# A change to a kernel

A Trainium2 kernel in raw Bass for eight cores. Each change is traced through the code before it is run; then its result is given, and at the end why.

## The reference

~~~python
import numpy as np
import jax
import jax.numpy as jnp
def _softmax(x, axis=-1):
    return jax.nn.softmax(x, axis=axis)
def _gelu(x):
    return jax.nn.gelu(x, approximate=True)
def _silu(x):
    return jax.nn.silu(x)
def _sigmoid(x):
    return jax.nn.sigmoid(x)
def _layernorm(x, axis=-1, eps=1e-05):
    m = jnp.mean(x, axis=axis, keepdims=True)
    v = jnp.var(x, axis=axis, keepdims=True)
    return (x - m) / jnp.sqrt(v + eps)
def _scatter_add(tgt, idx, src, axis=0):
    return tgt.at[idx].add(src)
def _segment_sum(src, seg, n):
    return jax.ops.segment_sum(src, seg, n)
kernel_name = 'mk_rec_standalone_d1_rec_r8_0b0195'
def setup_inputs(seed: int=0):
    np.random.seed(seed)
    _w = jnp.asarray
    def _rec_inputs():
        import jax
        import jax.numpy as jnp
        _rk = jax.random.key(seed)
        r_inputs = -0.000849101 + 1.0004 * jax.random.normal(jax.random.fold_in(_rk, 1), (512, 39, 16), jnp.float32)
        return r_inputs
    r_inputs = _rec_inputs()
    def _L0_rec_setup():
        import jax, jax.numpy as jnp
        import numpy as np
        B, F0, D = (256, 39, 16)
        CROSS = [128, 128, 128]
        key = jax.random.key(seed)
        k0, k1, k2, k3 = jax.random.split(key, 4)
        inputs = jax.random.normal(k0, (B, F0, D), dtype=jnp.float32)
        f0 = jax.random.normal(k1, (F0 * F0, CROSS[0]), dtype=jnp.float32) * 0.05
        f1 = jax.random.normal(k2, (CROSS[0] * F0, CROSS[1]), dtype=jnp.float32) * 0.05
        f2 = jax.random.normal(k3, (CROSS[1] * F0, CROSS[2]), dtype=jnp.float32) * 0.05
        return {'inputs': inputs, 'f0': f0, 'f1': f1, 'f2': f2}
    _L0_rec_all = _L0_rec_setup()
    _L0_rec_in = {k: v for k, v in _L0_rec_all.items() if k in ('f0', 'f1', 'f2')}
    del _L0_rec_all
    return {'r_inputs': r_inputs, 'L0_rec_f0': _L0_rec_in['f0'], 'L0_rec_f1': _L0_rec_in['f1'], 'L0_rec_f2': _L0_rec_in['f2']}
def reference(r_inputs, L0_rec_f0, L0_rec_f1, L0_rec_f2):
    import jax
    import jax.numpy as jnp
    def _L0_rec_ref(inputs, f0, f1, f2):
        import jax, jax.numpy as jnp
        import numpy as np
        B, F0, D = (256, 39, 16)
        CROSS = [128, 128, 128]
        filters = [f0, f1, f2]
        x0 = inputs
        xk = inputs
        outs = []
        for W in filters:
            b, f, d = x0.shape
            g = xk.shape[1]
            z = jnp.einsum('bfd,bgd->bfgd', x0, xk).reshape(b, f * g, d)
            cur = jnp.einsum('bpd,pm->bmd', z, W)
            outs.append(cur)
            xk = cur
        result = jnp.concatenate(outs, axis=1)
        return jnp.sum(result, axis=-1)
    y = _L0_rec_ref(r_inputs, L0_rec_f0, L0_rec_f1, L0_rec_f2)
    return y
_drawn_inputs = setup_inputs
def setup_inputs(seed=0):
    import zlib
    import numpy as np
    out = dict(_drawn_inputs(seed))
    spreads = {}
    factors = {}
    for name, (base, spread) in spreads.items():
        noise = np.random.default_rng([zlib.crc32(name.encode()), seed]).standard_normal(out[name].shape)
        drawn = base * np.exp(spread * noise) if base else spread * noise
        out[name] = jnp.asarray(drawn.astype(out[name].dtype))
    for name, factor in factors.items():
        out[name] = (out[name] * factor).astype(out[name].dtype)
    return out
~~~

## The kernel

This version passes the check below.

~~~python
from contextlib import ExitStack
import concourse.bass as bass
from concourse import mybir
ALU = mybir.AluOpType
ACT = mybir.ActivationFunctionType
F32 = mybir.dt.float32
F32R = mybir.dt.float32r
BF16 = mybir.dt.bfloat16
U8 = mybir.dt.uint8
AX_X = mybir.AxisListType.X
NCORES = 8
BATCH, F, D, M = 512, 39, 16, 128
B = BATCH // NCORES
N = B * D
P = 128
FULL = 6
PT = FULL + 1
RES = FULL
RES_ROW = 32
RES_TERMS = 3
RES_PAIRS = F * (F + 1) // 2 - FULL * P
RES_ROWS = (RES_TERMS - 1) * RES_ROW + RES_PAIRS
BW = N // 2
NB = N // BW
HEADS = 4
HW = N // HEADS
REST_ROW = 64
ROWS_HL = REST_ROW + F
SEL = (PT + 1) * P // 4
SEL_FIRST = 2
AT_FIRST = SEL_FIRST * P // 4
W0_PARTS = [(0, 1), (1, 2), (2, 4), (4, 7)]
TILE = 128
TILES = N // TILE
BT = TILE // D
F1 = F + 1
GF = 4
PIECES = [(f, min(GF, F - f)) for f in range(0, F, GF)]
NG = len(PIECES)
HALF = GF * M // 2
S_PARTS = [[(0, F1)]] * (TILES - 1) + [[(0, 8), (8, F1)]]
CHAINS = 2
KINDS = ["svsvsvsvvv"] * (TILES - 1) + ["ssvsvsvvvv"]
STEPS = [(j, i) for j in range(TILES) for i in range(NG)]
V_STEPS = [(j, i) for j, i in STEPS if KINDS[j][i] == "v"]
S_STEPS = [(j, i) for j, i in STEPS if KINDS[j][i] != "v"]
V_AT = {step: k for k, step in enumerate(V_STEPS)}
S_AT = {step: k for k, step in enumerate(S_STEPS)}
V_OF = [[i for i in range(NG) if KINDS[j][i] == "v"] for j in range(TILES)]
S_OF = [[i for i in range(NG) if KINDS[j][i] == "s"] for j in range(TILES)]
V_OPS = [sum(PIECES[i][1] for _, i in V_STEPS[:k]) for k in range(len(V_STEPS) + 1)]
RING = 3
W2_LOADS = [(i, min(i + 2, NG)) for i in range(0, NG, 2)]
WARM, WARM_GAP, WARM_COLS = 37, 6, 128
SHIFT_ORDER = [-1, 0, 1, 2, RES, 3, 4, 5]
L1_ORDER = [0, 1, 2, 3, 4, RES, 5]
SHIFTED = [(k, t) for k in range(NB) for t in SHIFT_ORDER]
SHIFT_AT = {item: u for u, item in enumerate(SHIFTED)}
AHEAD = 3
TWO_SHIFTS = [(0, 0), (0, 5)]
SEL_PARTS = [(-1, 0), (0, 1), (2, 4)]
SEL_BY_DVE = (1, 2)
SEL_BY_ACT = (4, PT)
SYM_AFTER = [[], [0], [1, 2]]
SPLIT = [(0, -1), (0, 0)]
X_PARTS = [(0, AT_FIRST + BW), (AT_FIRST + BW, SEL + N)]
X1L_AT = {(1, 1): 1}
Y1_AT = {(2, 1): 1}
SUM_AT = {(j + 1, 6): j for j in range(TILES - 2)}
STORE_AT = {(j + 1, 9): j for j in range(TILES - 2)}
QUADS = 4
QUAD_F = [[10, 10, 10, 9], [8, 9, 11, 11]]
QUAD_OF = [[quad for r in range(max(counts)) for quad in range(QUADS) if r < counts[quad]] for counts in QUAD_F]
BH = B // 2
ADDS = [[(g, g - 1) for g in range(1, len(groups))] for groups in S_OF]
A_TILES = [j for j in range(TILES) if "a" in KINDS[j]]
S_MAX = [max(len(groups) for groups in S_OF[i::2]) for i in range(2)]
def added_at(j, g):
    return max(k + 1 for k, add in enumerate(ADDS[j]) if g in add)
def rows_of(t):
    return RES_ROWS if t == RES else P
def pairs():
    four = [RES_PAIRS + 1 + (F - RES_PAIRS) * i // 11 for i in range(11)]
    partners = [[(f + s) % F for s in range(F // 2 + 1)] for f in range(F)]
    spare = [1 if f < RES_PAIRS else 0 if f in four else 2 for f in range(F)]
    for v in four:
        need = 4
        for s in range(F // 2, 0, -1):
            u = (v - s) % F
            if need and spare[u] and v in partners[u]:
                partners[u].remove(v)
                partners[v].append(u)
                spare[u] -= 1
                need -= 1
    left = [partners[f].pop() for f in range(RES_PAIRS)]
    base = [r % RES_ROW if r < RES_TERMS * RES_ROW and r % RES_ROW < RES_PAIRS else None for r in range(P)]
    others = [f for f in range(RES_PAIRS, F) for _ in range(4 if f in four else 3)]
    base = [others.pop(0) if f is None else f for f in base]
    chunks = [[partners[f].pop(0) for f in base] for _ in range(FULL)]
    copies = [left[r % RES_ROW] if r % RES_ROW < RES_PAIRS else None for r in range(RES_ROWS)]
    return base, chunks + [copies]
def cin(nc, xrows, xcols, xdiag, w0, w1, w2, y12t, y3):
    with ExitStack() as ctx:
        def sb(name, shape, dt=F32):
            return ctx.enter_context(nc.sbuf_tensor(name, shape, dt))
        def ps(name):
            return ctx.enter_context(nc.psum_tensor(name, [P, GF * M], F32))
        def sem(name):
            return ctx.enter_context(nc.semaphore(name))
        xrow = sb("xrow", [F, SEL + N])
        xhl = sb("xhl", [ROWS_HL, N], F32R)
        sel = sb("sel", [ROWS_HL, PT + 1, P], F32R)
        base = sb("base", [P, N])
        z = sb("z", [P, FULL, N])
        zres = sb("zres", [RES_ROWS, N], F32R)
        w0pair = sb("w0pair", [P, PT, 2, M])
        w0sym = sb("w0sym", [P, PT, M])
        w0res = sb("w0res", [RES_ROWS, M], F32R)
        w1raw = sb("w1raw", [P, F * M])
        w2raw = sb("w2raw", [P, F * M])
        w1h = sb("w1h", [P, F * M], F32R)
        w1l = sb("w1l", [P, F * M], F32R)
        x1h = sb("x1h", [P, N], F32R)
        x1l = sb("x1l", [P, N], F32R)
        xcol = sb("xcol", [P, TILES * F])
        acc = [sb(f"acc{i}", [P, CHAINS * M]) for i in range(2)]
        prod = [[sb(f"prod{i}_{g}", [P, GF * M]) for g in range(S_MAX[i])] for i in range(2)]
        first_group = sb("first_group", [P, GF * M])
        q = sb("q", [P, M])
        x2 = [sb(f"x2{i}", [P, M]) for i in range(2)]
        xd = sb("xd", [P, TILES * BT * F1])
        S = sb("S", [P, F1, B])
        y1 = sb("y1", [P, B])
        y3s = sb("y3s", [BH, 2, M])
        zeros = sb("zeros", [P, WARM_COLS], BF16)
        table = sb("table", [1, 8], BF16)
        vbank = [ps(f"vbank{i}") for i in range(RING)]
        sbank = [ps(f"sbank{i}") for i in range(RING)]
        l1bank = ps("l1bank")
        Sbank = ps("Sbank")
        Sbanks = [[l1bank if j in (0, 2) else Sbank, sbank[1]] for j in range(TILES)]
        y3bank = [l1bank, vbank[0]]
        l1out = [l1bank[:, :], Sbank[:, :]]
        shift_banks = [vbank[0], sbank[0], vbank[1], sbank[1], vbank[2], sbank[2]]
        zeros_ready = sem("zeros_ready")
        table_ready = sem("table_ready")
        x_loaded = [sem(f"x_loaded{i}") for i in range(len(X_PARTS))]
        gap_ready = sem("gap_ready")
        head_ready = sem("head_ready")
        rest_ready = sem("rest_ready")
        sel_ready = sem("sel_ready")
        sel_act_ready = sem("sel_act_ready")
        sel_dve_ready = sem("sel_dve_ready")
        half_full = sem("half_full")
        shift_full = sem("shift_full")
        base_ready = sem("base_ready")
        w0_loaded = [sem(f"w0_loaded{i}") for i in range(len(W0_PARTS))]
        w1_loaded = [sem(f"w1_loaded{i}") for i in range(NG)]
        w2_loaded = [sem(f"w2_loaded{i}") for i in range(len(W2_LOADS))]
        xcol_loaded = sem("xcol_loaded")
        xd_loaded = sem("xd_loaded")
        w0sym_ready = sem("w0sym_ready")
        w0res_ready = sem("w0res_ready")
        res_full = sem("res_full")
        res_head_ready = sem("res_head_ready")
        res_ready = sem("res_ready")
        z_ready = sem("z_ready")
        l1_done = sem("l1_done")
        x1h_ready = sem("x1h_ready")
        x1l_ready = sem("x1l_ready")
        l1_free = sem("l1_free")
        w1h_ready = sem("w1h_ready")
        w1l_ready = sem("w1l_ready")
        v_full = sem("v_full")
        v_ops = sem("v_ops")
        s_full = sem("s_full")
        s_done = sem("s_done")
        first_sum_ready = sem("first_sum_ready")
        fold_ready = sem("fold_ready")
        last_x2_ready = sem("last_x2_ready")
        adds_done = [sem(f"adds_done{j}") for j in range(TILES)]
        q_ready = sem("q_ready")
        x2_ready = sem("x2_ready")
        S_full = sem("S_full")
        S_stored = sem("S_stored")
        y3_full = [sem(f"y3_full{quad}") for quad in range(QUADS)]
        y3_first = sem("y3_first")
        y3_summed = sem("y3_summed")
        y_stored = sem("y_stored")
        def cols(f, n):
            return slice(f * M, (f + n) * M)
        def S_in(j, part):
            f0, f1 = S_PARTS[j][part]
            return Sbanks[j][part][:, 0:BT * (f1 - f0)].rearrange("p (b f) -> p f b", f=f1 - f0)
        def load_w1(engine, i):
            f, n = PIECES[i]
            engine.dma_start(w1raw[:, cols(f, n)], w1[:, cols(f, n)]).then_inc(w1_loaded[i], 16)
        def shift_bank(k, t):
            return shift_banks[SHIFT_AT[k, t] % len(shift_banks)]
        def split_bank(t, half):
            return (Sbank if t == 0 else l1bank) if half else shift_bank(0, t)
        def cols_of(k):
            return slice(k * BW, (k + 1) * BW)
        def x_in(c0, c1):
            at = AT_FIRST if c1 <= BW else SEL
            return xrow[:, at + c0:at + c1]
        def sel_in(t0, t1):
            at = 0 if t1 < SEL_FIRST else BW
            c0, c1 = (t0 + 1) * P // 4, (t1 + 1) * P // 4
            return xrow[:, at + c0:at + c1].bitcast(U8).rearrange("p (t r) -> p t r", r=P)
        def sel_out(row, t0, t1):
            return sel[row:row + F, t0 + 1:t1 + 1, :]
        block = ctx.enter_context(nc.Block())
        @block.sync
        def _(sp):
            c0, c1 = X_PARTS[0]
            sp.dma_start(xrow[:, c0:c1], xrows[:, c0:c1]).then_inc(x_loaded[0], 16)
            for part, (t0, t1) in enumerate(W0_PARTS):
                sp.dma_start(w0pair[:, t0:t1, :, :], w0[:, t0:t1, :, :]).then_inc(w0_loaded[part], 16)
            for i in range(NG):
                load_w1(sp, i)
            sp.dma_start(xcol[:, :], xcols[:, :]).then_inc(xcol_loaded, 16)
            sp.dma_start(xd[:, :], xdiag[:, :]).then_inc(xd_loaded, 16)
            for part, (i0, i1) in enumerate(W2_LOADS):
                at = slice(PIECES[i0][0] * M, sum(PIECES[i1 - 1]) * M)
                sp.dma_start(w2raw[:, at], w2[:, at]).then_inc(w2_loaded[part], 16)
            sp.wait_ge(l1_free, NB)
            sp.dma_start(y12t[0:M, :], y1[:, :]).then_inc(y_stored, 16)
            sp.wait_ge(y3_summed, QUADS - 1)
            sp.dma_start(y3[0:BH, :], y3s[:, 0, :]).then_inc(y_stored, 16)
            sp.wait_ge(S_stored, TILES - 1 + len(S_PARTS[-1]))
            sp.dma_start(y12t[M:2 * M, :], S[:, F, :]).then_inc(y_stored, 16)
            sp.wait_ge(y3_summed, 2 * (QUADS - 1))
            sp.dma_start(y3[BH:B, :], y3s[:, 1, :]).then_inc(y_stored, 16)
            sp.wait_ge(y_stored, 4 * 16)
        @block.tensor
        def _(pe):
            def shift(k, t):
                u = SHIFT_AT[k, t]
                if (k, t) in SPLIT:
                    pe.wait_ge(sel_ready, 2 * (SPLIT.index((k, t)) + 1))
                    for half in range(2):
                        at = slice(half * HW, (half + 1) * HW)
                        if t < 0:
                            pe.wait_ge(rest_ready, half + 1)
                        pe.matmul(split_bank(t, half)[:, at], sel[:, t + 1, :], xhl[:, at],
                                  start=True, stop=True).then_inc(shift_full if half else half_full, 1)
                    return
                if t < 0:
                    pe.wait_ge(rest_ready, (k + 1) * HEADS // NB)
                if k == 0 and t in [a for a, _ in SEL_PARTS]:
                    pe.wait_ge(sel_ready, 2 * ([a for a, _ in SEL_PARTS].index(t) + 1))
                if (k, t) == (0, SEL_BY_DVE[0]):
                    pe.wait_ge(sel_dve_ready, 2)
                if (k, t) == (0, RES):
                    pe.wait_ge(sel_act_ready, 2)
                if u >= len(shift_banks):
                    was = SHIFTED[u - len(shift_banks)]
                    if was[1] < 0:
                        pe.wait_ge(base_ready, was[0] + 2)
                    elif was[1] == RES:
                        pe.wait_ge(res_ready, was[0] + 1)
                    else:
                        pe.wait_ge(z_ready, was[0] * FULL + was[1] + 1)
                r = rows_of(max(t, 0))
                pe.matmul(shift_bank(k, t)[0:r, :], sel[:, t + 1, 0:r], xhl[:, cols_of(k)],
                          start=True, stop=True).then_inc(shift_full, 1)
            def layer1(k, t):
                if k == 0 and t in [a for a, _ in W0_PARTS]:
                    pe.wait_ge(w0sym_ready, [a for a, _ in W0_PARTS].index(t) + 1)
                if t == RES:
                    if k == 0:
                        pe.wait_ge(w0res_ready, 2)
                    pe.wait_ge(res_ready, k + 1)
                    pe.matmul(l1out[k], w0res[:, :], zres[:, cols_of(k)], start=False, stop=False)
                    return
                pe.wait_ge(z_ready, k * FULL + t + 1)
                mm = pe.matmul(l1out[k], w0sym[:, t, :], z[:, t, cols_of(k)],
                               start=(t == L1_ORDER[0]), stop=(t == L1_ORDER[-1]))
                if t == L1_ORDER[-1]:
                    mm.then_inc(l1_done, 1)
            def scores(j, i):
                f, n = PIECES[i]
                if KINDS[j][i] == "v":
                    k, bank, full = V_AT[j, i], vbank, v_full
                else:
                    k, bank, full = S_AT[j, i], sbank, s_full
                if j == 0:
                    pe.wait_ge(w1l_ready, i + 1)
                if i == 0 and j * TILE % BW == 0:
                    pe.wait_ge(x1l_ready, j * TILE // BW + 1)
                if k >= RING and KINDS[j][i] == "v":
                    pe.wait_ge(v_ops, V_OPS[k - RING + 1])
                elif k >= RING:
                    pe.wait_ge(s_done, k - RING + 1)
                out = bank[k % RING][:, 0:n * M]
                at = slice(j * TILE, (j + 1) * TILE)
                h, l = x1h[:, at], x1l[:, at]
                wh, wl = w1h[:, cols(f, n)], w1l[:, cols(f, n)]
                if i % 2 == 0:
                    pe.matmul(out, h, wh, start=True, stop=False)
                    pe.matmul(out, h, wl, start=False, stop=False)
                    pe.matmul(out, l, wh, start=False, stop=True).then_inc(full, 1)
                else:
                    pe.matmul(out, l, wh, start=True, stop=False)
                    pe.matmul(out, h, wh, start=False, stop=False)
                    pe.matmul(out, h, wl, start=False, stop=True).then_inc(full, 1)
            def sum_d(j):
                if j == TILES - 1:
                    pe.wait_ge(last_x2_ready, 1)
                else:
                    pe.wait_ge(x2_ready, j + 1)
                if j == 0:
                    pe.wait_ge(xd_loaded, 16)
                if j < 2:
                    pe.wait_ge(l1_free, j + 1)
                else:
                    pe.wait_ge(S_stored, j - 1 if j < 4 else j)
                x = xd[:, j * BT * F1:(j + 1) * BT * F1].rearrange("p (b f) -> p b f", f=F1)
                for part, (f0, f1) in enumerate(S_PARTS[j]):
                    pe.matmul(Sbanks[j][part][:, 0:BT * (f1 - f0)], x2[j % 2][:, :], x[:, :, f0:f1],
                              start=True, stop=True).then_inc(S_full, 1)
            def keep_warm(bank, n):
                for _ in range(n):
                    pe.matmul(bank[:, 0:WARM_COLS], zeros[:, 0:P], zeros[:, :], start=True, stop=True)
            def fields_to_y3(half):
                for part in range(len(W2_LOADS)):
                    pe.wait_ge(w2_loaded[part], 16)
                for f in range(F):
                    if half == 0 and f == 0:
                        pe.wait_ge(S_stored, TILES // 2)
                    if half == 1 and f in [f0 for f0, _ in S_PARTS[-1]]:
                        pe.wait_ge(S_stored, TILES + [f0 for f0, _ in S_PARTS[-1]].index(f))
                    quad = QUAD_OF[half][f]
                    last = f == F - 1 - QUAD_OF[half][::-1].index(quad)
                    mm = pe.matmul(y3bank[half][BH * quad:BH * (quad + 1), 0:M], S[:, f, half * BH:(half + 1) * BH],
                                   w2raw[:, cols(f, 1)], start=(f < QUADS), stop=last)
                    if last:
                        mm.then_inc(y3_full[quad], 1)
            pe.wait_ge(zeros_ready, 1)
            keep_warm(vbank[0], WARM)
            for item in SHIFTED[:AHEAD]:
                shift(*item)
            keep_warm(vbank[2], WARM_GAP)
            todo = SHIFTED[AHEAD:]
            for k in range(NB):
                for t in L1_ORDER:
                    layer1(k, t)
                    for _ in range(2 if (k, t) in TWO_SHIFTS else 1):
                        if todo:
                            shift(*todo.pop(0))
            for j, i in STEPS:
                scores(j, i)
                if (j, i) in SUM_AT:
                    sum_d(SUM_AT[j, i])
            sum_d(TILES - 2)
            fields_to_y3(0)
            pe.wait_ge(s_done, len(S_STEPS))
            sum_d(TILES - 1)
            fields_to_y3(1)
        @block.scalar
        def _(act):
            def head_w1(i):
                f, n = PIECES[i]
                act.wait_ge(w1_loaded[i], 16)
                act.activation(w1h[:, cols(f, n)], w1raw[:, cols(f, n)], ACT.Copy).then_inc(w1h_ready, 1)
            def head_x(part):
                at = slice(part * HW, (part + 1) * HW)
                act.activation(xhl[0:F, at], x_in(at.start, at.stop), ACT.Copy).then_inc(head_ready, 1)
            def copy_half_base(half):
                at = slice(half * HW, (half + 1) * HW)
                act.wait_ge(shift_full if half else half_full, 1)
                act.activation(base[:, at], split_bank(-1, half)[:, at], ACT.Copy).then_inc(base_ready, 1)
            def copy_base(k):
                act.wait_ge(shift_full, SHIFT_AT[k, -1] + 1)
                act.activation(base[:, cols_of(k)], shift_bank(k, -1)[:, :], ACT.Copy).then_inc(base_ready, 1)
            def head_res(k):
                act.wait_ge(res_full, k + 1)
                act.activation(zres[:, cols_of(k)], shift_bank(k, RES)[0:RES_ROWS, :], ACT.Copy).then_inc(res_head_ready, 1)
            def head_x1(k):
                act.wait_ge(l1_done, k + 1)
                act.activation(x1h[:, cols_of(k)], l1out[k], ACT.Copy).then_inc(x1h_ready, 1)
            def store_S(j):
                for part, (f0, f1) in enumerate(S_PARTS[j]):
                    act.wait_ge(S_full, j + part + 1)
                    act.activation(S[:, f0:f1, j * BT:(j + 1) * BT], S_in(j, part), ACT.Copy).then_inc(S_stored, 1)
            def first_y3(half):
                act.wait_ge(y3_full[0], half + 1)
                act.activation(y3s[:, half, :], y3bank[half][0:BH, 0:M], ACT.Copy).then_inc(y3_first, 1)
            def wait_until_free(j, g):
                if j >= 2 and g == len(S_OF[j - 2]) - 1:
                    act.wait_ge(x2_ready, j - 1)
                elif j >= 2 and g < len(S_OF[j - 2]):
                    act.wait_ge(adds_done[j - 2], added_at(j - 2, g))
            def scale(j, i):
                k = S_AT[j, i]
                f, n = PIECES[i]
                if KINDS[j][i] == "a":
                    if A_TILES.index(j):
                        act.wait_ge(first_sum_ready, A_TILES.index(j))
                    out = first_group
                else:
                    g = S_OF[j].index(i)
                    out = prod[j % 2][g]
                    wait_until_free(j, g)
                act.wait_ge(s_full, k + 1)
                for e in range(n):
                    op = act.activation(out[:, e * M:(e + 1) * M], sbank[k % RING][:, e * M:(e + 1) * M],
                                        ACT.Copy, scale=xcol[:, j * F + f + e:j * F + f + e + 1])
                op.then_inc(s_done, 1)
            c0, c1 = X_PARTS[1]
            act.dma_start(xrow[:, c0:c1], xrows[:, c0:c1]).then_inc(x_loaded[1], 16)
            act.wait_ge(zeros_ready, 1)
            act.activation(table[:, :], zeros[0:1, 0:8], ACT.Copy).then_inc(table_ready, 1)
            act.wait_ge(gap_ready, 1)
            act.wait_ge(x_loaded[0], 16)
            head_x(0)
            head_x(1)
            act.wait_ge(gap_ready, 2)
            act.wait_ge(x_loaded[1], 16)
            act.activation(sel_out(0, *SEL_BY_ACT), sel_in(*SEL_BY_ACT), ACT.Copy).then_inc(sel_act_ready, 1)
            copy_half_base(0)
            copy_half_base(1)
            act.activation(sel_out(REST_ROW, *SEL_BY_ACT), sel_in(*SEL_BY_ACT), ACT.Copy).then_inc(sel_act_ready, 1)
            act.wait_ge(x_loaded[1], 16)
            head_x(2)
            head_x(3)
            head_w1(0)
            head_res(0)
            head_w1(1)
            head_w1(2)
            copy_base(1)
            for i in range(3, 6):
                head_w1(i)
            head_x1(0)
            head_res(1)
            for i in range(6, NG):
                head_w1(i)
            head_x1(1)
            act.wait_ge(xcol_loaded, 16)
            for j, i in STEPS:
                if KINDS[j][i] != "v":
                    scale(j, i)
                if (j, i) in STORE_AT:
                    store_S(STORE_AT[j, i])
            store_S(TILES - 2)
            first_y3(0)
            store_S(TILES - 1)
            first_y3(1)
        @block.vector
        def _(dve):
            def rest_x(part):
                at = slice(part * HW, (part + 1) * HW)
                dve.wait_ge(head_ready, part + 1)
                dve.tensor_tensor(xhl[REST_ROW:ROWS_HL, at], x_in(at.start, at.stop), xhl[0:F, at].bitcast(F32),
                                  ALU.subtract).then_inc(rest_ready, 1)
            def products(k, t):
                r = rows_of(t)
                if k and t == 0:
                    dve.wait_ge(base_ready, 3)
                dve.wait_ge(shift_full, SHIFT_AT[k, t] + 1)
                dve.tensor_tensor(z[0:r, t, cols_of(k)], shift_bank(k, t)[0:r, :], base[0:r, cols_of(k)],
                                  ALU.mult).then_inc(z_ready, 1)
            def half_product(half):
                at = slice(half * HW, (half + 1) * HW)
                dve.wait_ge(base_ready, half + 1)
                if half:
                    dve.wait_ge(shift_full, SHIFT_AT[0, 0] + 1)
                else:
                    dve.wait_ge(half_full, 2)
                op = dve.tensor_tensor(z[:, 0, at], split_bank(0, half)[:, at], base[:, at], ALU.mult)
                if half:
                    op.then_inc(z_ready, 1)
            def res_product(k):
                dve.wait_ge(shift_full, SHIFT_AT[k, RES] + 1)
                bank = shift_bank(k, RES)[0:RES_ROWS, :]
                dve.tensor_tensor(bank, bank, base[0:RES_ROWS, cols_of(k)], ALU.mult).then_inc(res_full, 1)
            def res_rest(k):
                dve.wait_ge(res_head_ready, k + 1)
                out = zres[RES_ROW:RES_ROW + RES_PAIRS, cols_of(k)]
                dve.tensor_tensor(out, shift_bank(k, RES)[RES_ROW:RES_ROW + RES_PAIRS, :], out.bitcast(F32),
                                  ALU.subtract).then_inc(res_ready, 1)
            def rest_x1(k):
                dve.wait_ge(x1h_ready, k + 1)
                dve.tensor_tensor(x1l[:, cols_of(k)], l1out[k], x1h[:, cols_of(k)].bitcast(F32),
                                  ALU.subtract).then_inc(x1l_ready, 1)
            def sum_y1(k):
                at = slice(k * BW // D, (k + 1) * BW // D)
                dve.tensor_reduce(y1[:, at], l1out[k].rearrange("p (b d) -> p b d", d=D),
                                  AX_X, ALU.add).then_inc(l1_free, 1)
            def sum_y3(half):
                for quad in range(1, QUADS):
                    dve.wait_ge(y3_full[quad], half + 1)
                    if quad == 1:
                        dve.wait_ge(y3_first, half + 1)
                    else:
                        dve.wait_ge(y3_summed, half * (QUADS - 1) + quad - 1)
                    dve.tensor_tensor(y3s[:, half, :], y3bank[half][BH * quad:BH * (quad + 1), 0:M], y3s[:, half, :],
                                      ALU.add).then_inc(y3_summed, 1)
            def scale_and_sum(j, i):
                k = V_AT[j, i]
                f, n = PIECES[i]
                if i == V_OF[j][0] and j >= 2:
                    dve.wait_ge(x2_ready, j - 1)
                if i == V_OF[j][0] and j in A_TILES:
                    dve.wait_ge(s_done, S_AT[j, KINDS[j].index("a")] + 1)
                    dve.tensor_tensor(acc[j % 2][:, :], first_group[:, 0:HALF], first_group[:, HALF:2 * HALF],
                                      ALU.add).then_inc(first_sum_ready, 1)
                dve.wait_ge(v_full, k + 1)
                for e in range(n):
                    a = acc[j % 2][:, e % CHAINS * M:(e % CHAINS + 1) * M]
                    x = xcol[:, j * F + f + e:j * F + f + e + 1]
                    src = vbank[k % RING][:, e * M:(e + 1) * M]
                    if i == V_OF[j][0] and e < CHAINS and j not in A_TILES:
                        op = dve.tensor_scalar(a, src, x, None, ALU.mult)
                    else:
                        if i == V_OF[j][0] and e < CHAINS:
                            dve.wait_ge(first_sum_ready, A_TILES.index(j) + 1)
                        else:
                            dve.wait_ge(v_ops, V_OPS[k] + e + 1 - CHAINS)
                        op = dve.scalar_tensor_tensor(a, src, x, a, ALU.mult, ALU.add)
                    op.then_inc(v_ops, 1)
            def fold_last():
                j = TILES - 1
                dve.wait_ge(v_ops, V_OPS[V_AT[j, V_OF[j][-1]] + 1])
                dve.wait_ge(S_full, j - 1)
                dve.tensor_tensor(x2[j % 2][:, :], acc[j % 2][:, 0:M], acc[j % 2][:, M:2 * M],
                                  ALU.add).then_inc(fold_ready, 1)
                dve.wait_ge(fold_ready, 1)
                dve.wait_ge(q_ready, 1)
                dve.tensor_tensor(x2[j % 2][:, :], x2[j % 2][:, :], q[:, :], ALU.add).then_inc(last_x2_ready, 1)
            dve.memset(xhl[F // 32 * 32:REST_ROW, :].bitcast(F32), 0.0).then_inc(gap_ready, 1)
            dve.memset(sel[F // 32 * 32:REST_ROW, :, :].bitcast(F32), 0.0).then_inc(gap_ready, 1)
            dve.wait_ge(x_loaded[0], 16)
            rest_x(0)
            rest_x(1)
            dve.wait_ge(gap_ready, 2)
            dve.wait_ge(x_loaded[1], 16)
            dve.tensor_copy(sel_out(0, *SEL_BY_DVE), sel_in(*SEL_BY_DVE)).then_inc(sel_dve_ready, 1)
            dve.tensor_copy(sel_out(REST_ROW, *SEL_BY_DVE), sel_in(*SEL_BY_DVE)).then_inc(sel_dve_ready, 1)
            half_product(0)
            half_product(1)
            products(0, 1)
            products(0, 2)
            res_product(0)
            products(0, 3)
            products(0, 4)
            res_rest(0)
            products(0, 5)
            for t in range(3):
                products(1, t)
            res_product(1)
            products(1, 3)
            res_rest(1)
            products(1, 4)
            products(1, 5)
            rest_x1(0)
            sum_y1(0)
            dve.wait_ge(xcol_loaded, 16)
            for j, i in STEPS:
                if KINDS[j][i] == "v":
                    scale_and_sum(j, i)
                if (j, i) in X1L_AT:
                    rest_x1(X1L_AT[j, i])
                if (j, i) in Y1_AT:
                    sum_y1(Y1_AT[j, i])
            fold_last()
            sum_y3(0)
            sum_y3(1)
        @block.gpsimd
        def _(pool):
            def symmetrise(part):
                t0, t1 = W0_PARTS[part]
                pool.wait_ge(w0_loaded[part], 16)
                pool.tensor_tensor(w0sym[:, t0:t1, :], w0pair[:, t0:t1, 0, :], w0pair[:, t0:t1, 1, :],
                                   ALU.add).then_inc(w0sym_ready, 1)
            def rest_w1(i):
                f, n = PIECES[i]
                pool.wait_ge(w1h_ready, i + 1)
                pool.tensor_tensor(w1l[:, cols(f, n)], w1raw[:, cols(f, n)], w1h[:, cols(f, n)].bitcast(F32),
                                   ALU.subtract).then_inc(w1l_ready, 1)
            def add(j, k):
                into, other = ADDS[j][k]
                pool.wait_ge(s_done, S_AT[j, S_OF[j][into]] + 1)
                if k:
                    pool.wait_ge(adds_done[j], k)
                p, o = prod[j % 2][into], prod[j % 2][other]
                pool.tensor_tensor(p[:, :], o[:, :], p[:, :], ALU.add).then_inc(adds_done[j], 1)
            def fold(j):
                adds = ADDS[j]
                p = prod[j % 2][adds[-1][0]]
                pool.wait_ge(adds_done[j], len(adds))
                pool.tensor_tensor(p[:, 0:HALF], p[:, 0:HALF], p[:, HALF:2 * HALF], ALU.add).then_inc(adds_done[j], 1)
                pool.wait_ge(adds_done[j], len(adds) + 1)
                if j == TILES - 1:
                    pool.tensor_tensor(q[:, :], p[:, 0:M], p[:, M:2 * M], ALU.add).then_inc(q_ready, 1)
                    return
                pool.wait_ge(v_ops, V_OPS[V_AT[j, V_OF[j][-1]] + 1])
                pool.tensor_tensor(p[:, 0:HALF], p[:, 0:HALF], acc[j % 2][:, :], ALU.add).then_inc(adds_done[j], 1)
                if j >= 2:
                    pool.wait_ge(S_full, j - 1)
                pool.wait_ge(adds_done[j], len(adds) + 2)
                pool.tensor_tensor(x2[j % 2][:, :], p[:, 0:M], p[:, M:2 * M], ALU.add).then_inc(x2_ready, 1)
            pool.memset(zeros[:, :], 0.0).then_inc(zeros_ready, 1)
            pool.wait_ge(gap_ready, 2)
            pool.wait_ge(x_loaded[0], 16)
            pool.wait_ge(zeros_ready, 1)
            for part, (t0, t1) in enumerate(SEL_PARTS):
                if t1 >= SEL_FIRST:
                    pool.wait_ge(x_loaded[1], 16)
                if part:
                    pool.wait_ge(sel_ready, 2 * part)
                if part > 1 and SYM_AFTER[part - 1]:
                    pool.wait_ge(w0sym_ready, 1)
                pool.tensor_copy(sel_out(0, t0, t1), sel_in(t0, t1)).then_inc(sel_ready, 1)
                pool.wait_ge(sel_ready, 2 * part + 1)
                pool.tensor_copy(sel_out(REST_ROW, t0, t1), sel_in(t0, t1)).then_inc(sel_ready, 1)
                if part:
                    pool.wait_ge(sel_ready, 2 * part + 2)
                    for k in SYM_AFTER[part]:
                        symmetrise(k)
            pool.wait_ge(x_loaded[1], 16)
            pool.wait_ge(head_ready, HEADS)
            pool.wait_ge(w0sym_ready, len(W0_PARTS) - 1)
            pool.tensor_tensor(xhl[REST_ROW:ROWS_HL, BW:N], x_in(BW, N), xhl[0:F, BW:N].bitcast(F32),
                               ALU.subtract).then_inc(rest_ready, HEADS // NB)
            pool.wait_ge(rest_ready, HEADS)
            symmetrise(len(W0_PARTS) - 1)
            pool.wait_ge(w0sym_ready, len(W0_PARTS))
            last = RES_ROWS - RES_PAIRS
            pool.tensor_copy(w0res[:, :], w0sym[0:RES_ROWS, RES, :]).then_inc(w0res_ready, 1)
            pool.wait_ge(w0res_ready, 1)
            pool.tensor_tensor(w0res[last:RES_ROWS, :], w0sym[last:RES_ROWS, RES, :], w0res[last:RES_ROWS, :].bitcast(F32),
                               ALU.subtract).then_inc(w0res_ready, 1)
            pool.wait_ge(w0res_ready, 2)
            for i in range(NG):
                rest_w1(i)
            for j in range(TILES):
                for k in range(len(ADDS[j])):
                    add(j, k)
                fold(j)
_INS = ["xrows", "xcols", "xdiag", "w0", "w1", "w2"]
def kernel(r_inputs, L0_rec_f0, L0_rec_f1, L0_rec_f2):
    import numpy as np
    import concourse.bacc as bacc
    from concourse.bass_utils import run_bass_kernel_spmd
    x_all = np.asarray(r_inputs)
    f0 = np.asarray(L0_rec_f0).reshape(F, F, M)
    w0 = np.zeros((2, PT, P, M), f0.dtype)
    base, chunks = pairs()
    selects = np.zeros((F, PT + 1, P), np.uint8)
    selects[base, 0, np.arange(P)] = 1
    for t, partners in enumerate(chunks):
        for r, (f, g) in enumerate(zip(base, partners)):
            if g is None:
                continue
            selects[g, t + 1, r] = 1
            w0[0, t, r] = f0[f, g]
            if f != g:
                w0[1, t, r] = f0[g, f]
    w0 = w0.transpose(2, 1, 0, 3)
    selects = selects.reshape(F, -1).view(f0.dtype)
    w1, w2 = (np.asarray(w).reshape(F, M, M).transpose(1, 0, 2).reshape(M, F * M) for w in (L0_rec_f1, L0_rec_f2))
    in_maps = []
    for core in range(NCORES):
        x = x_all[core * B:(core + 1) * B]
        rows = x.transpose(1, 0, 2).reshape(F, N)
        tiles = x.transpose(0, 2, 1).reshape(TILES, TILE, F)
        xcols = tiles.transpose(1, 0, 2).reshape(TILE, -1)
        diag = np.zeros((TILE, TILES, BT, F1), x.dtype)
        for b in range(BT):
            diag[b * D:(b + 1) * D, :, b, :F] = tiles[:, b * D:(b + 1) * D, :].transpose(1, 0, 2)
            diag[b * D:(b + 1) * D, :, b, F] = 1
        xrows = np.concatenate([selects[:, :AT_FIRST], rows[:, :BW], selects[:, AT_FIRST:], rows[:, BW:]], axis=1)
        arrays = (xrows, xcols, diag.reshape(TILE, -1), w0, w1, w2)
        in_maps.append({n: np.ascontiguousarray(a) for n, a in zip(_INS, arrays)})
    nc = bacc.Bacc("TRN2", target_bir_lowering=False)
    args = [nc.dram_tensor(n, a.shape, F32, kind="ExternalInput").ap() for n, a in in_maps[0].items()]
    y12t = nc.dram_tensor("y12t", (2 * M, B), F32, kind="ExternalOutput").ap()
    y3 = nc.dram_tensor("y3", (B, M), F32, kind="ExternalOutput").ap()
    cin(nc, *args, y12t, y3)
    r = run_bass_kernel_spmd(nc, in_maps, core_ids=list(range(NCORES)))
    out = []
    for res in r.results:
        out.append(np.concatenate([res["y12t"].T, res["y3"]], axis=1))
    return np.ascontiguousarray(np.concatenate(out, axis=0))
~~~

## The check

Each version is built for the chip and then run in the instruction-level simulator with its race detector on. The run must end, and the outputs must be finite and agree with the reference within bounds. A version can fail by a data race, a semaphore race, a deadlock, NaN or inf, wrong values, a read of memory that it has not written, or a refusal by the build. The simulator fills memory that was never written with NaN and refuses most reads of bytes that still belong to an earlier tile. The race detector takes semaphore waits and drains, with what follows from them, as order. Queue order serves between TensorE's matmuls and transposes, except in the row-tile case below; on another engine it does not order a compute instruction's write after an earlier compute instruction's read, whatever the distance. It also counts as data races, when nothing orders them, two engines on one PSUM bank and 32-partition quadrant, reads included; two matmuls from different row tiles of one tiling mode into one bank and quadrant; and two Pool instructions in which different Q7 cores both read or both write the same 16 partitions, the cores being counted from each operand's start partition. A wait on an engine's compute instruction covers its earlier compute instructions. Most reads of SBUF or PSUM bytes last written under another tensor's name are refused, padding included.

## Change 1, to the kernel above

~~~diff
--- before.py
+++ after.py
@@ -27,7 +27,7 @@
 REST_ROW = 64
 ROWS_HL = REST_ROW + F
 SEL = (PT + 1) * P // 4
-SEL_FIRST = 2
+SEL_FIRST = 1
 AT_FIRST = SEL_FIRST * P // 4
 W0_PARTS = [(0, 1), (1, 2), (2, 4), (4, 7)]
 TILE = 128
@@ -51,18 +51,16 @@
 V_OPS = [sum(PIECES[i][1] for _, i in V_STEPS[:k]) for k in range(len(V_STEPS) + 1)]
 RING = 3
 W2_LOADS = [(i, min(i + 2, NG)) for i in range(0, NG, 2)]
-WARM, WARM_GAP, WARM_COLS = 37, 6, 128
+WARM, WARM_GAP, WARM_COLS = 36, 5, 128
 SHIFT_ORDER = [-1, 0, 1, 2, RES, 3, 4, 5]
 L1_ORDER = [0, 1, 2, 3, 4, RES, 5]
-SHIFTED = [(k, t) for k in range(NB) for t in SHIFT_ORDER]
+SHIFTED = [(0, t) for t in SHIFT_ORDER[1:]] + [(1, t) for t in SHIFT_ORDER]
 SHIFT_AT = {item: u for u, item in enumerate(SHIFTED)}
-AHEAD = 3
+AHEAD = 2
 TWO_SHIFTS = [(0, 0), (0, 5)]
-SEL_PARTS = [(-1, 0), (0, 1), (2, 4)]
-SEL_BY_DVE = (1, 2)
+SEL_PARTS = [(0, 1), (1, 2), (2, 4)]
 SEL_BY_ACT = (4, PT)
 SYM_AFTER = [[], [0], [1, 2]]
-SPLIT = [(0, -1), (0, 0)]
 X_PARTS = [(0, AT_FIRST + BW), (AT_FIRST + BW, SEL + N)]
 X1L_AT = {(1, 1): 1}
 Y1_AT = {(2, 1): 1}
@@ -99,7 +97,7 @@
     chunks = [[partners[f].pop(0) for f in base] for _ in range(FULL)]
     copies = [left[r % RES_ROW] if r % RES_ROW < RES_PAIRS else None for r in range(RES_ROWS)]
     return base, chunks + [copies]
-def cin(nc, xrows, xcols, xdiag, w0, w1, w2, y12t, y3):
+def cin(nc, xrows, xbase, xcols, xdiag, w0, w1, w2, y12t, y3):
     with ExitStack() as ctx:
         def sb(name, shape, dt=F32):
             return ctx.enter_context(nc.sbuf_tensor(name, shape, dt))
@@ -148,11 +146,12 @@
         gap_ready = sem("gap_ready")
         head_ready = sem("head_ready")
         rest_ready = sem("rest_ready")
+        late_rest_ready = sem("late_rest_ready")
         sel_ready = sem("sel_ready")
         sel_act_ready = sem("sel_act_ready")
-        sel_dve_ready = sem("sel_dve_ready")
         half_full = sem("half_full")
         shift_full = sem("shift_full")
+        base_loaded = sem("base_loaded")
         base_ready = sem("base_ready")
         w0_loaded = [sem(f"w0_loaded{i}") for i in range(len(W0_PARTS))]
         w1_loaded = [sem(f"w1_loaded{i}") for i in range(NG)]
@@ -197,16 +196,17 @@
             engine.dma_start(w1raw[:, cols(f, n)], w1[:, cols(f, n)]).then_inc(w1_loaded[i], 16)
         def shift_bank(k, t):
             return shift_banks[SHIFT_AT[k, t] % len(shift_banks)]
-        def split_bank(t, half):
-            return (Sbank if t == 0 else l1bank) if half else shift_bank(0, t)
+        def split_bank(half):
+            return Sbank if half else shift_bank(0, 0)
         def cols_of(k):
             return slice(k * BW, (k + 1) * BW)
         def x_in(c0, c1):
             at = AT_FIRST if c1 <= BW else SEL
             return xrow[:, at + c0:at + c1]
         def sel_in(t0, t1):
-            at = 0 if t1 < SEL_FIRST else BW
-            c0, c1 = (t0 + 1) * P // 4, (t1 + 1) * P // 4
+            u0, u1 = (PT, PT + 1) if t0 < 0 else (t0, t1)
+            at = 0 if u1 <= SEL_FIRST else BW
+            c0, c1 = u0 * P // 4, u1 * P // 4
             return xrow[:, at + c0:at + c1].bitcast(U8).rearrange("p (t r) -> p t r", r=P)
         def sel_out(row, t0, t1):
             return sel[row:row + F, t0 + 1:t1 + 1, :]
@@ -237,27 +237,26 @@
         def _(pe):
             def shift(k, t):
                 u = SHIFT_AT[k, t]
-                if (k, t) in SPLIT:
-                    pe.wait_ge(sel_ready, 2 * (SPLIT.index((k, t)) + 1))
+                if (k, t) == (0, 0):
+                    pe.wait_ge(sel_ready, 2)
                     for half in range(2):
                         at = slice(half * HW, (half + 1) * HW)
-                        if t < 0:
-                            pe.wait_ge(rest_ready, half + 1)
-                        pe.matmul(split_bank(t, half)[:, at], sel[:, t + 1, :], xhl[:, at],
+                        pe.wait_ge(rest_ready, half + 1)
+                        pe.matmul(split_bank(half)[:, at], sel[:, t + 1, :], xhl[:, at],
                                   start=True, stop=True).then_inc(shift_full if half else half_full, 1)
                     return
                 if t < 0:
-                    pe.wait_ge(rest_ready, (k + 1) * HEADS // NB)
+                    pe.wait_ge(late_rest_ready, 1)
                 if k == 0 and t in [a for a, _ in SEL_PARTS]:
                     pe.wait_ge(sel_ready, 2 * ([a for a, _ in SEL_PARTS].index(t) + 1))
-                if (k, t) == (0, SEL_BY_DVE[0]):
-                    pe.wait_ge(sel_dve_ready, 2)
+                if (k, t) == (1, -1):
+                    pe.wait_ge(sel_act_ready, 4)
                 if (k, t) == (0, RES):
                     pe.wait_ge(sel_act_ready, 2)
                 if u >= len(shift_banks):
                     was = SHIFTED[u - len(shift_banks)]
                     if was[1] < 0:
-                        pe.wait_ge(base_ready, was[0] + 2)
+                        pe.wait_ge(base_ready, 1)
                     elif was[1] == RES:
                         pe.wait_ge(res_ready, was[0] + 1)
                     else:
@@ -367,10 +366,6 @@
             def head_x(part):
                 at = slice(part * HW, (part + 1) * HW)
                 act.activation(xhl[0:F, at], x_in(at.start, at.stop), ACT.Copy).then_inc(head_ready, 1)
-            def copy_half_base(half):
-                at = slice(half * HW, (half + 1) * HW)
-                act.wait_ge(shift_full if half else half_full, 1)
-                act.activation(base[:, at], split_bank(-1, half)[:, at], ACT.Copy).then_inc(base_ready, 1)
             def copy_base(k):
                 act.wait_ge(shift_full, SHIFT_AT[k, -1] + 1)
                 act.activation(base[:, cols_of(k)], shift_bank(k, -1)[:, :], ACT.Copy).then_inc(base_ready, 1)
@@ -408,6 +403,7 @@
                     op = act.activation(out[:, e * M:(e + 1) * M], sbank[k % RING][:, e * M:(e + 1) * M],
                                         ACT.Copy, scale=xcol[:, j * F + f + e:j * F + f + e + 1])
                 op.then_inc(s_done, 1)
+            act.dma_start(base[:, 0:BW], xbase[:, :]).then_inc(base_loaded, 16)
             c0, c1 = X_PARTS[1]
             act.dma_start(xrow[:, c0:c1], xrows[:, c0:c1]).then_inc(x_loaded[1], 16)
             act.wait_ge(zeros_ready, 1)
@@ -419,9 +415,9 @@
             act.wait_ge(gap_ready, 2)
             act.wait_ge(x_loaded[1], 16)
             act.activation(sel_out(0, *SEL_BY_ACT), sel_in(*SEL_BY_ACT), ACT.Copy).then_inc(sel_act_ready, 1)
-            copy_half_base(0)
-            copy_half_base(1)
             act.activation(sel_out(REST_ROW, *SEL_BY_ACT), sel_in(*SEL_BY_ACT), ACT.Copy).then_inc(sel_act_ready, 1)
+            act.activation(sel_out(0, -1, 0), sel_in(-1, 0), ACT.Copy).then_inc(sel_act_ready, 1)
+            act.activation(sel_out(REST_ROW, -1, 0), sel_in(-1, 0), ACT.Copy).then_inc(sel_act_ready, 1)
             act.wait_ge(x_loaded[1], 16)
             head_x(2)
             head_x(3)
@@ -457,18 +453,18 @@
             def products(k, t):
                 r = rows_of(t)
                 if k and t == 0:
-                    dve.wait_ge(base_ready, 3)
+                    dve.wait_ge(base_ready, 1)
                 dve.wait_ge(shift_full, SHIFT_AT[k, t] + 1)
                 dve.tensor_tensor(z[0:r, t, cols_of(k)], shift_bank(k, t)[0:r, :], base[0:r, cols_of(k)],
                                   ALU.mult).then_inc(z_ready, 1)
             def half_product(half):
                 at = slice(half * HW, (half + 1) * HW)
-                dve.wait_ge(base_ready, half + 1)
                 if half:
                     dve.wait_ge(shift_full, SHIFT_AT[0, 0] + 1)
                 else:
-                    dve.wait_ge(half_full, 2)
-                op = dve.tensor_tensor(z[:, 0, at], split_bank(0, half)[:, at], base[:, at], ALU.mult)
+                    dve.wait_ge(base_loaded, 16)
+                    dve.wait_ge(half_full, 1)
+                op = dve.tensor_tensor(z[:, 0, at], split_bank(half)[:, at], base[:, at], ALU.mult)
                 if half:
                     op.then_inc(z_ready, 1)
             def res_product(k):
@@ -534,10 +530,6 @@
             dve.wait_ge(x_loaded[0], 16)
             rest_x(0)
             rest_x(1)
-            dve.wait_ge(gap_ready, 2)
-            dve.wait_ge(x_loaded[1], 16)
-            dve.tensor_copy(sel_out(0, *SEL_BY_DVE), sel_in(*SEL_BY_DVE)).then_inc(sel_dve_ready, 1)
-            dve.tensor_copy(sel_out(REST_ROW, *SEL_BY_DVE), sel_in(*SEL_BY_DVE)).then_inc(sel_dve_ready, 1)
             half_product(0)
             half_product(1)
             products(0, 1)
@@ -606,7 +598,7 @@
             pool.wait_ge(x_loaded[0], 16)
             pool.wait_ge(zeros_ready, 1)
             for part, (t0, t1) in enumerate(SEL_PARTS):
-                if t1 >= SEL_FIRST:
+                if t1 > SEL_FIRST:
                     pool.wait_ge(x_loaded[1], 16)
                 if part:
                     pool.wait_ge(sel_ready, 2 * part)
@@ -623,8 +615,8 @@
             pool.wait_ge(head_ready, HEADS)
             pool.wait_ge(w0sym_ready, len(W0_PARTS) - 1)
             pool.tensor_tensor(xhl[REST_ROW:ROWS_HL, BW:N], x_in(BW, N), xhl[0:F, BW:N].bitcast(F32),
-                               ALU.subtract).then_inc(rest_ready, HEADS // NB)
-            pool.wait_ge(rest_ready, HEADS)
+                               ALU.subtract).then_inc(late_rest_ready, 1)
+            pool.wait_ge(late_rest_ready, 1)
             symmetrise(len(W0_PARTS) - 1)
             pool.wait_ge(w0sym_ready, len(W0_PARTS))
             last = RES_ROWS - RES_PAIRS
@@ -639,7 +631,7 @@
                 for k in range(len(ADDS[j])):
                     add(j, k)
                 fold(j)
-_INS = ["xrows", "xcols", "xdiag", "w0", "w1", "w2"]
+_INS = ["xrows", "xbase", "xcols", "xdiag", "w0", "w1", "w2"]
 def kernel(r_inputs, L0_rec_f0, L0_rec_f1, L0_rec_f2):
     import numpy as np
     import concourse.bacc as bacc
@@ -659,7 +651,7 @@
             if f != g:
                 w0[1, t, r] = f0[g, f]
     w0 = w0.transpose(2, 1, 0, 3)
-    selects = selects.reshape(F, -1).view(f0.dtype)
+    selects = np.roll(selects, -1, axis=1).reshape(F, -1).view(f0.dtype)
     w1, w2 = (np.asarray(w).reshape(F, M, M).transpose(1, 0, 2).reshape(M, F * M) for w in (L0_rec_f1, L0_rec_f2))
     in_maps = []
     for core in range(NCORES):
@@ -672,7 +664,7 @@
             diag[b * D:(b + 1) * D, :, b, :F] = tiles[:, b * D:(b + 1) * D, :].transpose(1, 0, 2)
             diag[b * D:(b + 1) * D, :, b, F] = 1
         xrows = np.concatenate([selects[:, :AT_FIRST], rows[:, :BW], selects[:, AT_FIRST:], rows[:, BW:]], axis=1)
-        arrays = (xrows, xcols, diag.reshape(TILE, -1), w0, w1, w2)
+        arrays = (xrows, rows[base, :BW], xcols, diag.reshape(TILE, -1), w0, w1, w2)
         in_maps.append({n: np.ascontiguousarray(a) for n, a in zip(_INS, arrays)})
     nc = bacc.Bacc("TRN2", target_bir_lowering=False)
     args = [nc.dram_tensor(n, a.shape, F32, kind="ExternalInput").ap() for n, a in in_maps[0].items()]
~~~

### Trace

1. The hunks in order.
 - Constants: SEL_FIRST 1, so AT_FIRST = 32 and X_PARTS = (0,544),(544,1280). WARM is 36 and WARM_GAP 5. SHIFTED loses (0,-1), so it has 15 items. AHEAD is 2. SEL_PARTS is (0,1),(1,2),(2,4). SEL_BY_DVE and SPLIT go.
 - `cin` gains `xbase`. Semaphores late_rest_ready and base_loaded arrive and sel_dve_ready goes.
 - `split_bank(half)` gives Sbank or shift_bank(0,0). `sel_in` is re-indexed.
 - PE `shift`: waits on sel_ready, rest_ready, late_rest_ready, sel_act_ready and base_ready.
 - ACT: copy_half_base goes, a DMA into base[:,0:512] arrives, and two copies into selector slot 0 arrive.
 - DVE: base waits change and the two selector copies go, with their waits on gap_ready 2 and x_loaded[1].
 - Pool: the x_loaded test becomes `>`, and the late remainder increments late_rest_ready.
 - Host: `np.roll` of selects, `rows[base, :BW]`, `_INS`.

2. Host layout against `sel_in`. After the roll, slots 0..6 hold t=0..6 and slot 7 holds the base selector. A slot is 128 bytes = 32 columns. xrows is selects[0:32], rows[0:512], selects[32:256], rows[512:1024]. Slot 0 sits at columns 0:32, and `at = 0 if u1 <= SEL_FIRST` gives 0:32. Slot u≥1 sits at 32+512+(32u−32) = 512+32u, which equals BW+32u. The base slot is 736:768. `x_in(0,256)` is 32:288, `x_in(256,512)` is 288:544, and `x_in(512,1024)` starts at 256+512 = 768. All agree.

3. Does each reader of xrow wait for its part? Pool part 0 reads 0:32 after x_loaded[0]. Part 1 has t1=2 > 1 and waits x_loaded[1]; part 2 does too. ACT's copies of (4,7) at 640:736 and of (-1,0) at 736:768 stand after `act.wait_ge(x_loaded[1], 16)`. DVE lost its x_loaded[1] wait, but rest_x(0) and rest_x(1) reach only column 544. The removal is closed.

4. New input. `rows[base, :BW]` has shape (128,512), matching base[:,0:BW], F32 on both sides. The dictionary follows `_INS`, with xbase second, as `cin` takes it. The row is x[base[r]], which the selector matmul of high part plus remainder formed before. A plain DMA from ACT is allowed. SBUF and PSUM allocations do not change; semaphores total about 73 of the 256 on the core, of which some are reserved.

5. Who reads base[:,0:512]? half_product(0) first: `dve.wait_ge(base_loaded, 16)`, the full count. half_product(1), products(0,t) and res_product(0) follow on DVE behind that wait. base[:,512:1024] is written by copy_base(1), the only remaining increment of base_ready. products(1,0) waits `base_ready, 1`, and res_product(1) comes later on the same queue. No other write touches the DMA's columns.

6. Shift numbering: (0,0)=0, (0,1)=1, (0,2)=2, (0,RES)=3, (0,3)=4, (0,4)=5, (0,5)=6, (1,-1)=7, (1,0)=8, (1,1)=9, (1,2)=10, (1,RES)=11, (1,3)=12, (1,4)=13, (1,5)=14. Item (0,0) increments half_full once and shift_full once, so shift_full still reads u+1. half_product(0) waits half_full 1, and half_product(1) waits shift_full 1. copy_base(1) waits 8, the count at (1,-1).

7. Bank reuse over v0,s0,v1,s1,v2,s2. (0,5) reuses v0 and waits z_ready 1. That increment comes from half_product(1); does it cover half_product(0)'s read of v0? It is the earlier DVE instruction, so the wait covers it. (1,-1) in s0 waits z 2; (1,0) in v1 waits z 3. (1,1) in s1 waits res_ready 1, which follows ACT's head_res(0) through res_head_ready. (1,2) waits z 4, (1,RES) z 5, (1,3) z 6. (1,4) in s0 follows ACT's base copy through `base_ready, 1`. (1,5) waits z 7, the product of (1,0).

8. Split half 1 in Sbank. The next writer is layer1(1,0), after z_ready 7, while the reader incremented z_ready to 1. The half-0 read of v0 meets PE in Sbank, s0, then `keep_warm(vbank[2], ...)`, none of which is v0. The earlier warm matmuls in v0 precede in TensorE order and use the same 128-row tile, since K=103. No bank conflict.

9. Selector slots and their PE waits. (0,0) waits sel_ready 2, (0,1) 4, (0,2) 6, which also covers t=3. (0,RES) waits sel_act_ready 2, covering t=4,5,6. (1,-1) waits `sel_act_ready, 4`, the last of four ACT increments. Slot 0 rows 32..38 overlap the DVE memset, and ACT waits gap_ready 2 first. Rows 39..63 reach PE through Pool's gap_ready wait. Slot 1 is written by Pool after the same wait.

10. xhl. (0,0) waits rest_ready 1 and 2, now incremented by DVE alone; each follows head_ready 1 and 2 and the memset of the gap. Columns 512:1024: Pool waits head_ready 4, then increments late_rest_ready, which (1,-1) awaits before all k=1 shifts. No semaphore has two incrementing engines here, so no alternative increment can satisfy a wait.

11. Pool neighbours. Part 1 waits sel_ready 2, and each second copy waits for the first. Part 2 waits w0sym_ready 1. The late subtraction waits w0sym_ready 3, then `pool.wait_ge(late_rest_ready, 1)` stands before symmetrise(3). The Trainium skill's GPSIMD page says consecutive Pool instructions are no barrier between cores; these waits supply one at each shift from partition 64 to 0.

12. Can the schedule lock? PE runs (0,0),(0,1), then layer1(0,0) and shifts (0,2),(0,RES). After layer1(0,1) comes (0,3), after (0,2) comes (0,4), after (0,3) comes (0,5), after (0,4) comes (1,-1), after RES comes (1,0), after (0,5) come (1,1),(1,2). In k=1 the four left, (1,RES),(1,3),(1,4),(1,5), follow layers 0,1,2,3. Each layer1(k,t) finds its shift issued. layer1(0,4) needs w0sym 4 before (1,-1) issues; Pool needs head_ready 4 from ACT, and ACT reaches head_x(3) with no PE wait left. DVE's res_rest(0) needs head_res(0), which stands before copy_base(1) on ACT. res_product(1) waits shift_full 12, issued after layer1(1,0), whose product comes earlier on DVE. ACT's head_x1(0) needs l1_done 1, which needs only k=0 products. No cycle.

13. Handover to scores. Last users are v0 (1,3), s0 (1,4), v1 (1,5), s1 (1,1), v2 (1,2), s2 (1,RES). PE has passed res_ready 2 and z_ready 12 in layer1(1,RES) and layer1(1,5), so DVE's reads and ACT's read of s2 are ordered before any scores matmul.

14. Names. SHIFT_AT[0,-1] is no longer looked up: copy_base is called with k=1 only. SPLIT and SEL_BY_DVE have no remaining use. `sel_out(0, -1, 0)` is sel[0:39,0:1,:] and matches the (39,1,128) input.

15. Weighing: no fault is found. The riskiest new access is DVE's read of the DMA-loaded base, closed by `dve.wait_ge(base_loaded, 16)`; next is ACT's late slot 0, closed by `sel_act_ready, 4`. The forecast is a pass.

Verdict before the run: it passes the check (chance of passing: 93 in 100).

### Result

The version passed the check. It also gave the right result on a Trainium2 chip.

## Why change 1 passed

A near version failed with a semaphore race:

~~~text
SemaphoreRace: Pool (I-1406) increments semaphore 106:rest_ready from 2 to 4 and is not ordered after PE (I-124)'s wait for it >= 1, which can be met by DVE (I-899) (incremented it to 1) and also by this update: on hardware the wait may pass after either.
~~~

From that version to this one:

~~~diff
--- before.py
+++ after.py
@@ -147,4 +147,5 @@
         head_ready = sem("head_ready")
         rest_ready = sem("rest_ready")
+        late_rest_ready = sem("late_rest_ready")
         sel_ready = sem("sel_ready")
         sel_act_ready = sem("sel_act_ready")
@@ -246,5 +247,5 @@
                     return
                 if t < 0:
-                    pe.wait_ge(rest_ready, (k + 1) * HEADS // NB)
+                    pe.wait_ge(late_rest_ready, 1)
                 if k == 0 and t in [a for a, _ in SEL_PARTS]:
                     pe.wait_ge(sel_ready, 2 * ([a for a, _ in SEL_PARTS].index(t) + 1))
@@ -615,6 +616,6 @@
             pool.wait_ge(w0sym_ready, len(W0_PARTS) - 1)
             pool.tensor_tensor(xhl[REST_ROW:ROWS_HL, BW:N], x_in(BW, N), xhl[0:F, BW:N].bitcast(F32),
-                               ALU.subtract).then_inc(rest_ready, HEADS // NB)
-            pool.wait_ge(rest_ready, HEADS)
+                               ALU.subtract).then_inc(late_rest_ready, 1)
+            pool.wait_ge(late_rest_ready, 1)
             symmetrise(len(W0_PARTS) - 1)
             pool.wait_ge(w0sym_ready, len(W0_PARTS))
~~~

The easiest place to break was `rest_ready`. In the original kernel DVE raised it for the first two quarters of `xhl` and Pool added 2 for columns 512:1024. PE's early waits were safe because Pool first waited `head_ready, HEADS`. ACT made the last two head increments only after `copy_half_base(0)` and `copy_half_base(1)`, whose waits on `half_full` and `shift_full` could be met only after PE had passed its `rest_ready` waits.

The change removes both copies, since base columns 0:512 now come by DMA. ACT then reaches `head_x(3)` with no wait on PE, so that chain is gone. The near version kept Pool's increment on `rest_ready`, and the message names it: Pool (I-1406), 2 to 4, not ordered after PE (I-124)'s wait for >= 1, which DVE (I-899) can also meet. The rule, that a wait must not be open to unordered alternative increments, comes from the check and this message.

This version sends Pool's increment to `late_rest_ready`, and `pe.wait_ge(late_rest_ready, 1)` guards (1,-1). `rest_ready` is left with DVE's two ordered increments. DVE's read of the loaded base is closed by `dve.wait_ge(base_loaded, 16)`, the full DMA count. Whether the near version would give wrong data on a chip was not run.

The trace in hindsight. The forecast was right. Step 10 decided it: `rest_ready` is "now incremented by DVE alone", and `late_rest_ready` by Pool alone. No step says why this split became necessary, namely that the removed `copy_half_base` waits had ordered Pool after PE.

Step 12 is false in "needs only k=0 products". The l1_done increment sits on `layer1(0, 5)`, and PE before it also waits `w0res_ready` 2, `res_ready` 1, `w0sym_ready` 4 and, for shift (1,-1), `sel_act_ready` 4 and `late_rest_ready` 1. None of these needs `head_x1(0)`, so the conclusion of no cycle stands.

The pass settles the doubts about bank reuse, selector layout and deadlock in the simulator. The chip run gave the right result. No step rested on left-out lines.

To carry over. When a change removes instructions whose waits ran back to another engine, check every semaphore raised by two engines for increments that were ordered after a wait only through that removed chain.
